# A change to a kernel

A Trainium2 kernel in raw Bass. Each change is traced through the code before it is run; then its result is given, and at the end why.

## The inputs

From the reference program:

~~~python
kernel_name = 'mk_conv_preact_d4_conv_nchw64_r2_ce2bee'
~~~

The reference program's inputs, by name, type and shape:

~~~text
x: float32 [4, 32, 96, 96]
L0_conv_w_qkv: float32 [96, 32]
L0_conv_rel_h: float32 [1, 14, 1, 4]
L0_conv_rel_w: float32 [1, 1, 14, 4]
L1_conv_offset_w: float32 [18, 32, 3, 3]
L1_conv_offset_b: float32 [18]
L1_conv_mask_w: float32 [9, 32, 3, 3]
L1_conv_mask_b: float32 [9]
L1_conv_dcn_w: float32 [32, 32, 3, 3]
L2_conv_w1: float32 [32, 32, 16, 16, 2]
L2_conv_w2: float32 [32, 32, 16, 16, 2]
L2_conv_lin1_w: float32 [1024, 128]
L2_conv_lin1_b: float32 [128]
L2_conv_lin2_w: float32 [128, 32]
L2_conv_lin2_b: float32 [32]
L3_conv_w_hidden: float32 [192, 32, 1, 1]
L3_conv_b_hidden: float32 [192]
L3_conv_w_dw: float32 [192, 1, 3, 3]
L3_conv_b_dw: float32 [192]
L3_conv_w_out: float32 [32, 64, 1, 1]
L3_conv_b_out: float32 [32]
~~~

## The kernel

This version passes the check below. Parts that the changes do not touch are left out, as marked.

~~~python
from contextlib import ExitStack, contextmanager
import numpy as np
import concourse.bass as bass
from concourse import mybir
F=mybir.dt.float32; ALU=mybir.AluOpType; ACT=mybir.ActivationFunctionType; AX=mybir.AxisListType
B, C, H, W = 4, 32, 96, 96
P = B * C
NPIX = H * W
ds = bass.ds
XPARTS = 6
@contextmanager
def when(eng, flag):
# ... lines 13 to 17 left out
def stage_norm(nc, name, x_sb, xpad, pad, far=None, x_dram=None, loads=(), zeroed=None, blocks=()):
    wide = xpad.shape[2]
    with ExitStack() as ctx:
        stats = ctx.enter_context(nc.sbuf_tensor(name + "_stats", [P, 18, 6], F))
        agg = ctx.enter_context(nc.sbuf_tensor(name + "_agg", [P, 8], F))
        var_ready = ctx.enter_context(nc.semaphore(name + "_var_ready"))
        root_ready = ctx.enter_context(nc.semaphore(name + "_root_ready"))
# ... lines 25 to 30 left out
        block = ctx.enter_context(nc.Block())
        mean, var, std, rstd, t = (agg[:, k:k + 1] for k in range(5))
        @block.gpsimd
        def _(pool):
            with when(pool, far):
                if zeroed is not None:
                    nc.gpsimd.memset(zeroed, 0.0).then_inc(zeros_done, 1)
                nc.gpsimd.memset(xpad[:, 0:pad, :], 0.0)
                nc.gpsimd.memset(xpad[:, H + pad:, :], 0.0)
                nc.gpsimd.memset(xpad[:, pad:H + pad, 0:pad], 0.0)
                nc.gpsimd.memset(xpad[:, pad:H + pad, W + pad:wide], 0.0)
        @block.sync
        def _(sp):
            with when(sp, far):
                if x_dram is not None:
                    for k in range(XPARTS):
                        part = slice(k * NPIX // XPARTS, (k + 1) * NPIX // XPARTS)
                        sp.dma_start(x_sb[:, part], x_dram[:, part]).then_inc(x_in[k], 16)
                for to, source in loads:
                    sp.dma_start(to, source).then_inc(const_in, 16)
                if blocks:
                    sp.wait_ge(zeros_done, 1)
                for to, source in blocks:
                    sp.dma_start(to, source).then_inc(const_in, 16)
                if len(loads) + len(blocks) > 0:
                    sp.wait_ge(const_in, 16 * (len(loads) + len(blocks)))
# ... lines 57 to 82 left out
        def _(act):
            with when(act, far):
                act.wait_ge(var_ready, 1)
                nc.scalar.activation(std, var, ACT.Sqrt).then_inc(root_ready, 1)
BLK, HALO, HEADS = 8, 3, 4
# ... lines 88 to 94 left out
def wait(eng, s, w, k, c):
    if isinstance(w, int):
        if k * w + c > 0:
            eng.wait_ge(s, k * w + c)
    else:
        eng.wait_ge(s, w * k + c)
NROW = W // BLK
# ... lines 102 to 104 left out
def stage_attention(nc, x_dram, x_sb, wqkvT, rel, halves, headmask, ident_d, q_dram, v_dram):
    PADDED = H + 2 * HALO
    VGROUP = 4 * P
    NVG = -(-PADDED * PADDED // VGROUP)
    XROWS = -(-NVG * VGROUP // PADDED)
    with ExitStack() as outer:
        sb = lambda n, s, dt=F: outer.enter_context(nc.sbuf_tensor("at_" + n, s, dt))
        xp = sb("xp", [P, XROWS, PADDED])
        kp = sb("kp", [P, PADDED, PADDED])
        wbd = sb("wbd", [P, 3, P])
        relc = sb("relc", [P, WIN])
        relhw = sb("relhw", [P, WIN, WIN])
        half = sb("half", [P, 2])
        hm = sb("hm", [P, HEADS])
        ident = sb("ident", [P, P])
        stage_norm(nc, "gn0", x_sb, xp, HALO, x_dram=x_dram,
# ... lines 121 to 147 stand in the diff
                                        half[:, 0:1], None, ALU.mult).then_inc(keys_out, 1)
# ... lines 149 to 209 stand in the diff
            qhalf = [sbc(f"qhalf{i}", [P, HALFROW, Q64]) for i in range(2)]
            kw = [sbc(f"kw{i}", [P, NK]) for i in range(2)]
            qw = [sbc(f"qw{i}", [P, HEADS, Q64]) for i in range(2)]
            vs = [sbc(f"vs{i}", [HK, 2, P]) for i in range(VSRING)]
# ... lines 214 to 244 left out
            def _(sp):
# ... lines 246 to 250 left out
                def values(w):
                    y0, x0 = corner(w // NROW, w % NROW)
                    if w >= VSRING:
                        sp.wait_ge(pv_done, w + 1 - VSRING)
                    if w >= 2:
                        sp.wait_ge(v_loaded[w % 2], 32 * (w // 2))
                    image = v_dram[0:PADDED * PADDED, :].rearrange("(y x) c -> y x c", y=PADDED)
                    for c in range(2):
                        sp.dma_start(vs[w % VSRING][:, c, :], image[y0 + WIN // 2 * c:y0 + WIN // 2 * (c + 1), x0:x0 + WIN, :]).then_inc(v_loaded[w % 2], 16)
# ... lines 260 to 267 left out
            def _(pool):
# ... lines 269 to 284 left out
                def step(w, gy, x):
# ... lines 286 to 295 left out
            def _(dve):
# ... lines 297 to 319 left out
                def step(w, gy, x):
# ... lines 321 to 335 left out
            def _(act):
# ... lines 337 to 348 left out
                def step(w, gy, x):
# ... lines 350 to 359 left out
            def _(pe):
# ... lines 361 to 390 left out
                def step(w, g, i):
# ... lines 392 to 411 left out
def host_consts():
    p = np.arange(P)
    return dict(
        halves=np.stack([(p % D < D // 2), (p % D >= D // 2)], 1).astype(np.float32),
        headmask=((p % C)[:, None] // D == np.arange(HEADS)[None]).astype(np.float32),
        ident=np.eye(P, dtype=np.float32))
I32 = mybir.dt.int32
U32 = mybir.dt.uint32
TAPS = 9
TR = 8
NSTRIP, TPS = H // TR, TR * W // P
UNITS = TPS * B
EDGE = 2
TY, TX = H + 2 * EDGE, 112
TROWS = TY - 1
ENTRY = 4 * C
GROWS = 9
RING = 4
def stage_deform_far(nc, x_sb, convw, biasr, coord, base_ix, dcn, ident_d, xn_d, table, x_save, far):
    with ExitStack() as ctx:
        restored = ctx.enter_context(nc.semaphore("df_restored"))
        block = ctx.enter_context(nc.Block())
        @block.sync
        def _(sp):
            with when(sp, far):
                sp.dma_start(x_sb[:, :], x_save).then_inc(restored, 16)
                sp.wait_ge(restored, 16)
    LOADS = 16 * 3 * B
    with ExitStack() as outer:
        sb = lambda n, s, dt=F: outer.enter_context(nc.sbuf_tensor("df_" + n, s, dt))
        ident = sb("ident", [P, P])
# ... lines 443 to 447 left out
        with ExitStack() as ctx:
            xp = ctx.enter_context(nc.sbuf_tensor("df_xp", [P, TY, TX], F))
            stage_norm(nc, "gnf", x_sb, xp, EDGE, far)
            sem = lambda n: ctx.enter_context(nc.semaphore("dt_" + n))
            rows = [ctx.enter_context(nc.sbuf_tensor(f"dt_rows{i}", [P, GROWS + 1, TX], F)) for i in range(2)]
            stage = [ctx.enter_context(nc.sbuf_tensor(f"dt_stage{i}", [TX, GROWS, B, 2, C], F)) for i in range(2)]
            zeros = ctx.enter_context(nc.sbuf_tensor("dt_zeros", [1, 64], F))
# ... lines 455 to 487 left out
            def _(pool):
                with when(pool, far):
                    nc.gpsimd.memset(zeros[:, :], 0.0).then_inc(zeros_ready, 1)
                    pool.wait_ge(loaded, 16 * 6)
                    nc.gpsimd.tensor_tensor(base[:, :, :, :].rearrange("p u a k -> p u (a k)"), base[:, :, :, :].rearrange("p u a k -> p u (a k)"),
                                            bias[:, 0:18].unsqueeze(1).broadcast_to([P, UNITS, 18]), ALU.add)
# ... lines 494 to 548 left out
        with ExitStack() as ctx:
            sem = lambda n: ctx.enter_context(nc.semaphore("df_" + n))
            sbc = lambda n, s, dt=F: ctx.enter_context(nc.sbuf_tensor("df_" + n, s, dt))
# ... lines 552 to 617 left out
                    def mix(s, u):
                        t, b = u // B, u % B
                        wait(pe, turned_sb, s, UNITS, u + 1)
                        if b == 0:
                            wait(pe, added, s, TPS, t - 1)
                        for k in range(TAPS):
                            mm = nc.tensor.matmul(ops[t % 2][C * b:C * b + C, 0:P], wd[:, k, :], gts[u % 2][:, k, :],
                                                  start=(k == 0), stop=(k == TAPS - 1))
                        mm.then_inc(mixed, 1)
# ... lines 627 to 655 left out
            def _(pool):
                with when(pool, far):
                    def strip(s, i, first, last):
                        wait(pool, coords_ready, s, 1, 1)
                        for u in range(UNITS):
                            wait(pool, turned, s, UNITS, u + 1 - RING)
                            pool.sem_inc(slot_free, 1)
                            for k in range(TAPS):
                                pool.indirect_dma_start(gat[u % RING][:, k, :, :].rearrange("p a c -> p (a c)"), None, table,
                                                        bass.IndirectOffsetOnAxis(ap=ixu[i][:, u, k:k + 1], axis=0)
                                                        ).then_inc(gathered[u % RING], 16)
                    strips(pool, strip)
# ... lines 668 to 764 left out
        var_ready = ctx.enter_context(nc.semaphore(name + "_var_ready"))
        root_ready = ctx.enter_context(nc.semaphore(name + "_root_ready"))
        step_done = ctx.enter_context(nc.semaphore(name + "_step_done"))
        const_in = ctx.enter_context(nc.semaphore(name + "_const_in"))
        block = ctx.enter_context(nc.Block())
        mean, var, std, rstd, t = (agg[:, k:k + 1] for k in range(5))
        @block.sync
        def _(sp):
            for to, source in loads:
                sp.dma_start(to, source).then_inc(const_in, 16)
            sp.wait_ge(const_in, 16 * len(loads))
# ... lines 776 to 794 left out
        def _(act):
            act.wait_ge(var_ready, 1)
            nc.scalar.activation(std, var, ACT.Sqrt).then_inc(root_ready, 1)
def stage_deform_near(nc, x_sb, convw, convb, sel, bars, dcn, shifts, caps, ident_d, image, pixels, map_d, corner_d, x_save, far):
    with ExitStack() as ctx:
        sb = lambda n, s, dt=F: ctx.enter_context(nc.sbuf_tensor("dn_" + n, s, dt))
        sem = lambda n: ctx.enter_context(nc.semaphore("dn_" + n))
        psum = lambda n, s: ctx.enter_context(nc.psum_tensor("dn_" + n, s, F))
# ... lines 803 to 809 left out
        ident = sb("ident", [P, P])
# ... lines 811 to 828 left out
        mix = [[sb(f"mix{i}_{b}", [PATCH, COLS]) for b in range(B)] for i in range(2)]
# ... lines 830 to 833 left out
        mps = [psum(f"mps{b}", [P, 512]) for b in range(B)]
        sps = psum("sps", [P, 512])
        ops = psum("ops", [P, 512])
        cps = psum("cps", [P, 512])
        rps = psum("rps", [P, 512])
        zeroed, chunk_ready, saved = sem("zeroed"), sem("chunk_ready"), sem("saved")
# ... lines 840 to 847 left out
        block = ctx.enter_context(nc.Block())
# ... lines 849 to 1042 left out
        def _(act):
# ... lines 1044 to 1050 left out
            def distance_y(j):
                act.wait_ge(rep_in, 16 * (j + 1))
                rows = hat_y.rearrange("p (r n) -> p r n", r=DR)
                for c in range(3):
                    part = rows[:, c:DR:3, :]
# ... lines 1056 to 1116 left out
        def _(pool):
            def scale(j):
# ... lines 1119 to 1138 left out
        def _(dve):
# ... lines 1140 to 1160 left out
            def keep(s):
                t, k = divmod(s, DSTEPS)
                dve.wait_ge(sample_done, s + 1)
                if k == 0 and t >= 2:
                    dve.wait_ge(contracted, t - 1)
                nc.vector.tensor_copy(sampled[t % 2][:, :, :, 4 * k:4 * k + 4],
                                      sps[:, 0:COLS].rearrange("p (t m j) -> p t m j", t=TAPS, j=4)).then_inc(mix_dve, 1)
# ... lines 1168 to 1210 left out
def host_l1d(ow, ob, mw, mb, dw):
# ... lines 1212 to 1238 left out
    py = np.arange(DR)
# ... lines 1240 to 1252 left out
    return dict(convw=convw.reshape(3 * C, 3, C), convb=bias.reshape(P, 1), caps=caps.reshape(P, 1), sel=sel, bars=bars.reshape(STACK - DATA, -1),
                dcnbd=wd.reshape(P, 2 + B, C), shifts=UNIT * shifts.reshape(NROWS, 7))
KX, KY = 32, 16
M1 = M2 = 4
L1_IN, HIDN = C * M1 * M2 * 2, 128
FW = 2 * KY + 2 * M2
NG = 4
# ... lines 1260 to 1265 stand in the diff
        sb = lambda n, s, dt=F: outer.enter_context(nc.sbuf_tensor("fo_" + n, s, dt))
        ident = sb("ident", [P, P])
        fw = sb("fw", [W, FW])
        fh = sb("fh", [H, 2, 2 * KX])
        ch = sb("ch", [H, 2, 2 * M1])
# ... lines 1271 to 1286 stand in the diff
            sbc = lambda n, s, dt=F: ctx.enter_context(nc.sbuf_tensor("ff_" + n, s, dt))
            psum = lambda n, s: ctx.enter_context(nc.psum_tensor("ff_" + n, s, F))
            stats = sbc("stats", [P, 18, 6])
            agg = sbc("agg", [P, 8])
            rows = [sbc(f"rows{i}", [P, LRows, W]) for i in range(2)]
            xt = [sbc(f"xt{i}", [W, LRows, P]) for i in range(2)]
# ... lines 1293 to 1299 stand in the diff
            mean, var, std, rstd, t = (agg[:, k:k + 1] for k in range(5))
            G8 = H // LRows
# ... lines 1302 to 1308 stand in the diff
                    w = (w1, w2)[g // 2]
# ... lines 1310 to 1323 stand in the diff
                    nc.vector.bn_stats(stats[:, k, :], x_sb[:, k * 512:(k + 1) * 512]).then_inc(step, 1)
                dve.wait_ge(step, 18)
                nc.vector.bn_aggr(agg[:, 0:2], stats[:, :, :]).then_inc(step, 1)
                dve.wait_ge(step, 19)
                nc.vector.tensor_scalar(var, var, 1e-5, None, ALU.add).then_inc(var_ready, 1)
                dve.wait_ge(root_ready, 1)
                nc.vector.reciprocal(rstd, std).then_inc(step, 1)
                dve.wait_ge(step, 20)
                nc.vector.tensor_tensor(t, rstd, rstd, ALU.mult).then_inc(step, 1)
                dve.wait_ge(step, 21)
                nc.vector.tensor_tensor(t, t, var, ALU.mult).then_inc(step, 1)
                dve.wait_ge(step, 22)
                nc.vector.tensor_scalar(t, t, -0.5, 1.5, ALU.mult, ALU.add).then_inc(step, 1)
                dve.wait_ge(step, 23)
                nc.vector.tensor_tensor(rstd, rstd, t, ALU.mult).then_inc(step, 1)
                dve.wait_ge(step, 24)
                def normalise(g, s):
                    wait(dve, turned, g, 1, -1)
                    nc.vector.tensor_scalar(rows[s][:, :, :].rearrange("p r c -> p (r c)"), x_sb[:, ds(g * (LRows * W), LRows * W)],
                                            mean, rstd, ALU.subtract, ALU.mult).then_inc(rows_ready, 1)
                def keep(g, s):
                    wait(dve, turned, g, 1, 1)
                    wait(dve, y_done, g, 1, -1)
                    nc.vector.tensor_copy(xt[s][:, :, :].rearrange("p r n -> p (r n)"), tps[s][0:W, :, :].rearrange("p k n -> p (k n)")).then_inc(xt_ready, 1)
# ... lines 1348 to 1364 left out
            def _(act):
                act.wait_ge(var_ready, 1)
                nc.scalar.activation(std, var, ACT.Sqrt).then_inc(root_ready, 1)
                def keep(g, s):
                    wait(act, y_done, g, 1, 1)
                    nc.scalar.copy(y[:, :, ds(g * LRows, LRows)], yps[s][:, 0:LRows * FW].rearrange("p (r f) -> p f r", r=LRows)).then_inc(y_sb, 1)
# ... lines 1371 to 1379 left out
            def _(pe):
# ... lines 1381 to 1415 left out
                for k in range(KY):
                    pe.wait_ge(yt_sb, (2 * k + 1) // 4 + 1)
                    for part in range(2):
                        mm = nc.tensor.matmul(zps[k // 8][:, 64 * (k % 8):64 * (k % 8) + 64], yt[:, 2 * k + part, :], fh[:, part, :],
                                              start=(part == 0), stop=(part == 1))
# ... lines 1421 to 1423 left out
                for k in range(M2):
                    for part in range(2):
                        mm = nc.tensor.matmul(yps[0][:, 8 * k:8 * k + 8], yt[:, 2 * KY + M2 * part + k, :], ch[:, part, :],
                                              start=(part == 0), stop=(part == 1))
                mm.then_inc(z_done, 1)
        with ExitStack() as ctx:
# ... lines 1430 to 1479 stand in the diff
                                   ops[q % 2][:, 0:4 * H].rearrange("p (y r h) -> p h y r", y=2, r=2)).then_inc(g_sb, 1)
                for q in range(H // 4):
                    act.wait_ge(gturned, q + 1)
                    if q >= 2:
                        act.wait_ge(back, q - 1)
# ... lines 1485 to 1516 stand in the diff
                dve.wait_ge(c_ready, 1)
                for q in range(H // 4):
                    dve.wait_ge(back, q + 1)
                    xv = x_sb[:, 4 * W * q:4 * W * q + 4 * W]
# ... lines 1521 to 1549 stand in the diff
                    for j in range(4):
                        mm = nc.tensor.transpose(tps[q % 2][0:2 * KX, P * j:P * j + P], z2[:, 4 * q + j, :, :].rearrange("p r k -> p (r k)"), ident[:, :])
                    mm.then_inc(oturned, 1)
                for q in range(KY // 2):
                    pe.wait_ge(ot_sb, q // 2 + 1)
                    if q >= 2:
                        pe.wait_ge(g_sb, q - 1)
                    for j in range(2):
                        mm = nc.tensor.matmul(ops[q % 2][:, 2 * H * j:2 * H * j + 2 * H], ot[:, 2 * q + j, :], ih[:, :], start=True, stop=True)
                    mm.then_inc(g_done, 1)
                pe.wait_ge(g_sb, KY // 2)
                pe.wait_ge(ot_sb, KY // 4)
                def turn(q):
                    if q >= 2:
                        pe.wait_ge(gt_sb, q - 1)
                    nc.tensor.transpose(tps[q % 2][:, 0:P], g[:, 4 * q:4 * q + 4, :, :].rearrange("p h y r -> p (h y r)"), ident[:, :]).then_inc(gturned, 1)
                def along_width(q):
# ... lines 1567 to 1569 left out
                    nc.tensor.matmul(ops[q % 2][:, 0:4 * W], gt[q % 2][:, 0, :], iw[:, :, :].rearrange("p a w -> p (a w)"), start=True, stop=True).then_inc(back, 1)
# ... lines 1571 to 1575 left out
def host_l2():
# ... lines 1577 to 1604 left out
    cw = cft(W, np.arange(M2).astype(f8))
    fw[:, 2 * KY:2 * KY + M2], fw[:, 2 * KY + M2:] = cw.real, cw.imag
    kx = np.concatenate([np.arange(16), np.arange(H - 16, H)])
    h = np.arange(H)
    t = 2 * np.pi * ((h[:, None] * kx[None]) % H) / H
    fh = np.zeros((H, 2, KX, 2))
# ... lines 1611 to 1613 left out
    ch = np.zeros((H, 2, M1, 2))
    ch[:, 0, :, 0], ch[:, 0, :, 1] = cc.real, cc.imag
    ch[:, 1, :, 0], ch[:, 1, :, 1] = -cc.imag, cc.real
    ih = np.zeros((2, KX, 2, H))
# ... lines 1618 to 1623 stand in the diff
    iw = np.zeros((4, KY * 2, 4, W))
    for a in range(4):
        iw[a, :, a] = i1.reshape(KY * 2, W)
    r = dict(fw=fw, fh=fh.reshape(H, 2, 2 * KX), ch=ch.reshape(H, 2, 2 * M1), ih=ih.reshape(2 * KX, 2 * H), iw=iw.reshape(P, 4, W))
    return {k: np.ascontiguousarray(v).astype(np.float32) for k, v in r.items()}
EDGE1 = 1
HID = 2 * C
# ... lines 1631 to 1634 left out
def stage_fftconv(nc, x_sb, whid, wdw, bdw, whv, dwv, wout, bout, ones_d, dft_d, out):
    with ExitStack() as outer:
        sb = lambda n, s, dt=F: outer.enter_context(nc.sbuf_tensor("fc_" + n, s, dt))
# ... lines 1638 to 1645 left out
        xp = sb("xp", [P, H + 2, W + 2])
        stage_norm(nc, "gn3", x_sb, xp, 1,
                   loads=((wk[:, :, :], wdw), (wtmp[:, :], whid), (bd[:, :], bdw), (wv[:, :, :], whv), (tap[:, :], dwv), (bo[:, :], bout), (dft[:, :, :], dft_d)),
                   zeroed=wo[:, :, :], blocks=[(wo[HID * (b % 2):HID * (b % 2) + HID, b // 2, C * b:C * b + C], wout) for b in range(B)])
        with ExitStack() as ctx:
            sem = lambda n: ctx.enter_context(nc.semaphore("fc_" + n))
            sbc = lambda n, s, dt=F: ctx.enter_context(nc.sbuf_tensor("fc_" + n, s, dt))
            psum = lambda n, s: ctx.enter_context(nc.psum_tensor("fc_" + n, s, F))
# ... lines 1654 to 1663 left out
            hps = psum("hps", [P, 512])
            ops = psum("ops", [P, 512])
# ... lines 1666 to 1670 left out
            out_done, x_done, stored = sem("out_done"), sem("x_done"), sem("stored")
# ... lines 1672 to 1683 left out
            def _(pool):
                for i in range(2):
                    nc.gpsimd.memset(hv[i][:, :, :, 0:1], 0.0).then_inc(edges, 1)
                    nc.gpsimd.memset(hv[i][:, :, :, W + 1:W + 2], 0.0).then_inc(edges, 1)
                nc.gpsimd.memset(hv[0][:, :, 0:1, 1:W + 1], 0.0).then_inc(edges, 1)
                pool.wait_ge(tapped, 2 * TAPS * (NSTRIP - 2))
                nc.gpsimd.memset(hv[1][:, :, TR + 1:TR + 2, 1:W + 1], 0.0).then_inc(edges, 1)
# ... lines 1691 to 1714 left out
            def _(act):
# ... lines 1716 to 1725 left out
                def hidden(s, i, u):
                    a, h = u % 2, u // 2
                    if not there(s):
                        return
                    wait(act, hidden_done, s, 4, u + 1)
                    if u == 0:
                        wait(act, tapped, s, 2 * TAPS, -2 * TAPS)
                    first = 1 if isinstance(s, int) and s == 0 and h == 0 else 0
                    rows = 4 if isinstance(s, int) and s == NSTRIP - 1 and h == 1 else 5
                    nc.scalar.activation(hv[i][:, a, 5 * h + first:5 * h + rows, 1:W + 1],
                                         hps[:, first * W:rows * W].rearrange("p (r c) -> p r c", c=W),
                                         ACT.Identity, bias=tap[:, TAPS + 1:TAPS + 2]).then_inc(hidden_sb, 1)
# ... lines 1738 to 1755 left out
            def _(dve):
                def taps(s, i, ts):
                    if not there(s):
                        return
                    for t in ts:
                        dy, dx = t // 3, t % 3
                        for a in range(2):
# ... lines 1763 to 1768 left out
                            at = hv[i][:, a, dy:dy + TR, dx:dx + W]
                            to = vsb[i][:, a, :].rearrange("p (r c) -> p r c", c=W)
# ... lines 1771 to 1815 left out
            def _(pe):
# ... lines 1817 to 1833 left out
                def hidden(s, u, then=None):
                    a, h = u % 2, u // 2
                    if then is not None:
                        may_forward(s + (-2), then)
                    if not there(s):
                        return
                    wait(pe, hidden_sb, s, 4, u)
                    nc.tensor.matmul(hps[:, 0:5 * W], wv[:, a, :], xp[:, ds(s * TR + 5 * h, 5), 1:W + 1], start=True, stop=True).then_inc(hidden_done, 1)
# ... lines 1842 to 1951 left out
        lin2=i["L2_conv_lin2_w"], b2=np.tile(i["L2_conv_lin2_b"], B)[:, None],
# ... lines 1953 to 1961 left out
~~~

## The check

Each version is built for the chip and then run in the instruction-level simulator with its race detector on. The run must end, and the outputs must be finite and agree with the reference within bounds. A version can fail by a data race, a semaphore race, a deadlock, NaN or inf, wrong values, a read of memory that it has not written, or a refusal by the build. The simulator fills memory that was never written with NaN and refuses most reads of bytes that still belong to an earlier tile.

## Change 1, to the kernel above

~~~diff
--- before.py
+++ after.py
@@ -121,27 +121,36 @@
                    loads=((relc[:, :], rel), (half[:, :], halves), (hm[:, :], headmask), (ident[:, :], ident_d)),
                    zeroed=wbd[:, :, :], blocks=[(wbd[C * b:C * b + C, :, C * b:C * b + C], wqkvT) for b in range(B)])
         with ExitStack() as ctx:
-            sem = lambda n: ctx.enter_context(nc.semaphore("ap_" + n))
+            projection_sems = []
+            def sem(n):
+                projection_sems.append(nc.alloc_semaphore("ap_" + n))
+                return projection_sems[-1]
             ps = [ctx.enter_context(nc.psum_tensor(f"ap_ps{i}", [P, 512], F)) for i in range(4)]
             vps = [ctx.enter_context(nc.psum_tensor(f"ap_vps{i}", [P, 512], F)) for i in range(2)]
             vrow = [ctx.enter_context(nc.sbuf_tensor(f"ap_vrow{i}", [P, 4, P], F)) for i in range(2)]
             qrow = [ctx.enter_context(nc.sbuf_tensor(f"ap_qrow{i}", [P, NROW, Q64], F)) for i in range(2)]
             keys_done, keys_out, queries_done, queries_out = sem("keys_done"), sem("keys_out"), sem("queries_done"), sem("queries_out")
-            stored = [sem("stored0"), sem("stored1")]
+            q_stored, v_stored = [sem("q_stored0"), sem("q_stored1")], [sem("v_stored0"), sem("v_stored1")]
             values_done, values_out = sem("values_done"), sem("values_out")
             block = ctx.enter_context(nc.Block())
-            KROWS = PADDED // 3
+            KPAIRS = PADDED // 6
+            ROUNDS = max(KPAIRS, NVG)
             @block.sync
             def _(sp):
-                with sp.Fori(0, NROW // 2) as i:
-                    for s in range(2):
-                        sp.wait_ge(queries_out, i * 4 + (2 * s + 2))
-                        sp.dma_start(q_dram[:, ds(i * 2 + s, 1), :, :].rearrange("p y x q -> p (y x) q"), qrow[s][:, :, :]).then_inc(stored[s], 16)
-                for g in range(NVG):
+                def store_queries(i):
+                    sp.wait_ge(queries_out, 2 * i + 2)
+                    sp.dma_start(q_dram[:, i, :, :].rearrange("p x q -> p (x q)"), qrow[i % 2][:, :, :].rearrange("p x q -> p (x q)")).then_inc(q_stored[i % 2], 16)
+                def store_values(g):
                     sp.wait_ge(values_out, g + 1)
-                    sp.dma_start(v_dram[g * VGROUP:(g + 1) * VGROUP, :].rearrange("(a p) c -> p a c", a=4), vrow[g % 2][:, :, :]).then_inc(stored[g % 2], 16)
+                    sp.dma_start(v_dram[g * VGROUP:(g + 1) * VGROUP, :].rearrange("(a p) c -> p a c", a=4), vrow[g % 2][:, :, :]).then_inc(v_stored[g % 2], 16)
+                for i in range(ROUNDS):
+                    if i < NROW:
+                        store_queries(i)
+                    if i < NVG:
+                        store_values(i)
                 for s in range(2):
-                    sp.wait_ge(stored[s], 16 * (NROW // 2 + (NVG + 1 - s) // 2))
+                    sp.wait_ge(q_stored[s], 16 * (NROW // 2))
+                    sp.wait_ge(v_stored[s], 16 * ((NVG + 1 - s) // 2))
             @block.vector
             def _(dve):
                 nc.vector.tensor_scalar(relhw[:, :, :], relc[:, :].unsqueeze(2).broadcast_to([P, WIN, WIN]),
@@ -149,61 +158,57 @@
                 dve.wait_ge(keys_out, 1)
                 nc.vector.scalar_tensor_tensor(relhw[:, :, :], relc[:, :].unsqueeze(1).broadcast_to([P, WIN, WIN]),
                                                half[:, 1:2], relhw[:, :, :], ALU.mult, ALU.add)
-                with dve.Fori(0, KROWS // 2) as i:
-                    for s in range(2):
-                        dve.wait_ge(keys_done, i * 2 + s + 1)
-                        nc.vector.tensor_copy(kp[:, ds(i * 6 + 3 * s, 3), :],
-                                              ps[s][:, 0:3 * PADDED].rearrange("p (r c) -> p r c", r=3)).then_inc(keys_out, 1)
+                for k in range(2 * KPAIRS):
+                    dve.wait_ge(keys_done, k + 1)
+                    nc.vector.tensor_copy(kp[:, 3 * k:3 * k + 3, :], ps[k % 2][:, 0:3 * PADDED].rearrange("p (r c) -> p r c", r=3)).then_inc(keys_out, 1)
             @block.scalar
             def _(act):
-                def half_row(i, r, h, j):
-                    act.wait_ge(queries_done, i * 4 + (2 * r + h + 1))
-                    if h == 0 and j is not None:
-                        wait(act, stored[r], j, 16, 0)
-                    nc.scalar.activation(qrow[r][:, :, 32 * h:32 * h + 32].rearrange("p x (r c) -> p x r c", r=4),
+                def half_row(i, h):
+                    act.wait_ge(queries_done, 2 * i + h + 1)
+                    if h == 0 and i >= 2:
+                        act.wait_ge(q_stored[i % 2], 16 * (i // 2))
+                    nc.scalar.activation(qrow[i % 2][:, :, 32 * h:32 * h + 32].rearrange("p x (r c) -> p x r c", r=4),
                                          ps[2 + h][:, 0:4 * W].rearrange("p (r x c) -> p x r c", r=4, x=NROW),
                                          ACT.Copy, scale=D ** -0.5).then_inc(queries_out, 1)
-                for r in range(2):
-                    for h in range(2):
-                        half_row(0, r, h, None)
-                with act.Fori(1, NROW // 2) as i:
-                    for r in range(2):
-                        for h in range(2):
-                            half_row(i, r, h, i)
-                for g in range(NVG):
+                def values(g):
                     act.wait_ge(values_done, g + 1)
                     if g >= 2:
-                        act.wait_ge(stored[g % 2], 16 * (NROW // 2 + g // 2))
+                        act.wait_ge(v_stored[g % 2], 16 * (g // 2))
                     nc.scalar.copy(vrow[g % 2][:, :, :].rearrange("p a c -> p (a c)"), vps[g % 2][:, :]).then_inc(values_out, 1)
+                for i in range(ROUNDS):
+                    if i < NROW:
+                        half_row(i, 0)
+                        half_row(i, 1)
+                    if i < NVG:
+                        values(i)
             @block.tensor
             def _(pe):
-                def key_rows(i, s):
-                    wait(pe, keys_out, i, 2, s)
-                    nc.tensor.matmul(ps[s][:, 0:3 * PADDED], wbd[:, 1, :], xp[:, ds(i * 6 + 3 * s, 3), :],
-                                     start=True, stop=True).then_inc(keys_done, 1)
-                def query_rows(i, s):
-                    wait(pe, queries_out, i, 2, s - 1)
-                    nc.tensor.matmul(ps[2 + s][:, 0:4 * W], wbd[:, 0, :],
-                                     xp[:, ds(i * 8 + (HALO + 4 * s), 4), HALO:HALO + W],
-                                     start=True, stop=True).then_inc(queries_done, 1)
-                def both(i):
-                    for s in range(2):
-                        key_rows(i, s)
-                        query_rows(i, s)
-                both(0)
-                with pe.Fori(1, NROW) as i:
-                    both(i)
-                with pe.Fori(NROW, KROWS // 2) as i:
-                    for s in range(2):
-                        key_rows(i, s)
-                pixels = xp[:, :, :].rearrange("p r c -> p (r c)")
-                for g in range(NVG):
+                def key_rows(k):
+                    if k >= 2:
+                        pe.wait_ge(keys_out, k)
+                    nc.tensor.matmul(ps[k % 2][:, 0:3 * PADDED], wbd[:, 1, :], xp[:, 3 * k:3 * k + 3, :], start=True, stop=True).then_inc(keys_done, 1)
+                def query_rows(i, h):
+                    if i >= 1:
+                        pe.wait_ge(queries_out, 2 * i + h - 1)
+                    o = BLK * i + HALO + 4 * h
+                    nc.tensor.matmul(ps[2 + h][:, 0:4 * W], wbd[:, 0, :], xp[:, o:o + 4, HALO:HALO + W], start=True, stop=True).then_inc(queries_done, 1)
+                def values(g):
                     if g >= 2:
                         pe.wait_ge(values_out, g - 1)
+                    pixels = xp[:, :, :].rearrange("p r c -> p (r c)")
                     for a in range(4):
                         o = g * VGROUP + a * P
                         mm = nc.tensor.matmul(vps[g % 2][:, P * a:P * a + P], pixels[:, o:o + P], wbd[:, 2, :], start=True, stop=True)
                     mm.then_inc(values_done, 1)
+                for i in range(ROUNDS):
+                    for h in range(2):
+                        if i < KPAIRS:
+                            key_rows(2 * i + h)
+                        if i < NROW:
+                            query_rows(i, h)
+                    if i < NVG:
+                        values(i)
+        nc.clear_and_free_semaphores(projection_sems)
         with ExitStack() as ctx:
             sem = lambda n: ctx.enter_context(nc.semaphore("at_" + n))
             sbc = lambda n, s, dt=F: ctx.enter_context(nc.sbuf_tensor("at_" + n, s, dt))
@@ -1260,6 +1265,8 @@
 GX = KX // NG
 MODES = GX * KY
 ZM = NG * B * 2
+JG = 2 * M1 * M2 // NG
+KH = GX // 2
 LRows = 8
 def stage_fourier(nc, x_sb, fw_d, fh_d, ch_d, ih_d, iw_d, w1, w2, lin1, b1, lin2, b2, ident_d):
     with ExitStack() as outer:
@@ -1271,16 +1278,15 @@
         ih = sb("ih", [2 * KX, 2 * H])
         iw = sb("iw", [P, 4, W])
         wts = sb("wts", [P, C, GX, KY * 2])
-        l1w = sb("l1w", [C, 2 * M1 * M2, HIDN])
+        l1w = sb("l1w", [P, JG, HIDN])
         b1s = sb("b1s", [HIDN, 1])
         l2w = sb("l2w", [HIDN, C])
         b2s = sb("b2s", [P, 1])
         y = sb("y", [P, FW, H])
         yt = sb("yt", [H, FW, P])
         z = sb("z", [P, KX, KY, 2])
-        zi = sb("zi", [P, B, GX, KY * 2])
         flat = sb("flat", [P, M1, M2, 2])
-        fl = sb("fl", [C, B, 2 * M1 * M2])
+        zst = sb("zst", [P, 2, GX, KY, NG, B, 2])
         corr = sb("corr", [P, 1])
         with ExitStack() as ctx:
             sem = lambda n: ctx.enter_context(nc.semaphore("ff_" + n))
@@ -1293,7 +1299,7 @@
             tps = [psum(f"tps{i}", [P, 2, 512]) for i in range(2)]
             yps = [psum(f"yps{i}", [P, 512]) for i in range(2)]
             zps = [psum(f"zps{i}", [P, 512]) for i in range(2)]
-            loaded_first, loaded, moved, root_ready, var_ready, step = sem("loaded_first"), sem("loaded"), sem("moved"), sem("root_ready"), sem("var_ready"), sem("step")
+            loaded_first, loaded, root_ready, var_ready, step = sem("loaded_first"), sem("loaded"), sem("root_ready"), sem("var_ready"), sem("step")
             rows_ready, turned, xt_ready, y_done, y_sb = sem("rows_ready"), sem("turned"), sem("xt_ready"), sem("y_done"), sem("y_sb")
             yturned, yt_sb, z_done, z_sb = sem("yturned"), sem("yt_sb"), sem("z_done"), sem("z_sb")
             block = ctx.enter_context(nc.Block())
@@ -1302,7 +1308,7 @@
             @block.sync
             def _(sp):
                 loads = [(ident[:, :], ident_d), (fw[:, :], fw_d), (fh[:, :, :], fh_d), (ch[:, :, :], ch_d), (ih[:, :], ih_d),
-                         (iw[:, :, :], iw_d), (l1w[:, :, :], lin1.rearrange("(c j) n -> c j n", c=C)), (b1s[:, :], b1), (l2w[:, :], lin2), (b2s[:, :], b2)]
+                         (iw[:, :, :], iw_d), (b1s[:, :], b1), (l2w[:, :], lin2), (b2s[:, :], b2)]
                 for k, (dst, src) in enumerate(loads):
                     sp.dma_start(dst, src).then_inc(loaded_first if k < 4 else loaded, 16)
                 for g in range(NG):
@@ -1310,14 +1316,12 @@
                     k0 = GX * (g % 2)
                     sp.dma_start(wts[C * g:C * g + C, :, :, :].rearrange("i o k y -> i o (k y)"),
                                  w[:, :, k0:k0 + GX, :, :].rearrange("i o k y r -> i o (k y r)")).then_inc(loaded, 16)
-                sp.wait_ge(loaded, 160)
-                sp.wait_ge(z_sb, 3)
-                for b in range(B):
-                    for g in range(NG):
-                        sp.dma_start(zi[C * g:C * g + C, b, :, :].rearrange("i k y -> i (k y)"),
-                                     z[C * b:C * b + C, GX * g:GX * g + GX, :, :].rearrange("i k y r -> i (k y r)")).then_inc(moved, 16)
-                    sp.dma_start(fl[:, b, :], flat[C * b:C * b + C, :, :, :].rearrange("c a b r -> c (a b r)")).then_inc(moved, 16)
-                sp.wait_ge(moved, 16 * B * (NG + 1))
+                for g in range(NG):
+                    sp.dma_start(l1w[C * g:C * g + C, :, :], lin1.rearrange("(c j) n -> c j n", c=C)[:, JG * g:JG * g + JG, :]).then_inc(loaded, 16)
+                sp.wait_ge(loaded, 16 * (5 + 2 * NG))
+            @block.gpsimd
+            def _(pool):
+                nc.gpsimd.memset(zst[:, :, :, :, :, :, :], 0.0)
             @block.vector
             def _(dve):
                 for k in range(18):
@@ -1430,50 +1434,57 @@
             sem = lambda n: ctx.enter_context(nc.semaphore("fb_" + n))
             sbc = lambda n, s, dt=F: ctx.enter_context(nc.sbuf_tensor("fb_" + n, s, dt))
             psum = lambda n, s: ctx.enter_context(nc.psum_tensor("fb_" + n, s, F))
-            wst = [sbc(f"wst{i}", [P, C, KY, 2]) for i in range(2)]
-            zst = [sbc(f"zst{i}", [P, 2, KY, NG, B, 2]) for i in range(2)]
-            o = sbc("o", [C, B, NG, GX, KY * 2])
+            fls = sbc("fls", [P, JG, B])
+            o = sbc("o", [P, 2, 512])
             hb = sbc("hb", [HIDN, B])
             g = sbc("g", [P, H, KY, 2])
             z2 = sbc("z2", [P, KY, 2, KX])
             ot = sbc("ot", [2 * KX, KY, P])
             gt = [sbc(f"gt{i}", [P, 4, P]) for i in range(2)]
+            pp = psum("pp", [P, 4, 512])
             mps = [psum(f"mps{i}", [P, 512]) for i in range(2)]
             hps = psum("hps", [P, 512])
             cps = psum("cps", [P, 512])
-            tps = [psum(f"tps{i}", [P, 512]) for i in range(2)]
-            ops = [psum(f"ops{i}", [P, 512]) for i in range(2)]
-            staged, mixed, o_sb, moved = sem("staged"), sem("mixed"), sem("o_sb"), sem("moved")
+            tps, ops = mps, [hps, cps]
+            grouped, fl_dve, fl_act = sem("grouped"), sem("fl_dve"), sem("fl_act")
+            staged_dve, staged_act, mixed, o_dve, o_act, returned = sem("staged_dve"), sem("staged_act"), sem("mixed"), sem("o_dve"), sem("o_act"), sem("returned")
             h_done, h_ready, c_done, c_ready = (sem(n) for n in ("h_done", "h_ready", "c_done", "c_ready"))
-            sorted_, oturned, ot_sb, g_done, g_sb = sem("sorted"), sem("oturned"), sem("ot_sb"), sem("g_done"), sem("g_sb")
+            sorted_dve, sorted_act, oturned, ot_sb, g_done, g_sb = sem("sorted_dve"), sem("sorted_act"), sem("oturned"), sem("ot_sb"), sem("g_done"), sem("g_sb")
             gturned, gt_sb, back, added = sem("gturned"), sem("gt_sb"), sem("back"), sem("added")
-            zeroed, zstaged, mix_begun = sem("zeroed"), sem("zstaged"), sem("mix_begun")
             block = ctx.enter_context(nc.Block())
-            @block.sync
-            def _(sp):
-                sp.wait_ge(o_sb, NG * GX)
-                for b in range(B):
-                    sp.dma_start(z[C * b:C * b + C, :, :, :].rearrange("i k y r -> i (k y r)"),
-                                 o[:, b, :, :, :].rearrange("i q k y -> i (q k y)")).then_inc(moved, 16)
-                sp.wait_ge(moved, 16 * B)
-            @block.gpsimd
-            def _(pool):
-                for i in range(2):
-                    nc.gpsimd.memset(zst[i][:, :, :, :, :, :], 0.0).then_inc(zeroed, 1)
+            HALFZ = 2 * KH * KY
+            def modes(q, h):
+                return pp[C * q:C * q + C, :, HALFZ * h:HALFZ * h + HALFZ].rearrange("p b (n r) -> p n b r", r=2)
+            def blocks(q, h, part):
+                return zst[C * q:C * q + C, part, KH * h:KH * h + KH, :, q, :, :].rearrange("p k y b r -> p (k y) b r")
+            def back_sorted(h, c):
+                return (z2[:, c:KY:4, :, 4 * KH * h:4 * KH * h + 4 * KH],
+                        pp[:, c, HALFZ * h:HALFZ * h + HALFZ].rearrange("p (q m r) -> p m r q", m=KY // 4, r=2))
             @block.scalar
             def _(act):
-                def stage(k, s):
-                    wait(act, mixed, k, 1, -1)
-                    nc.scalar.copy(wst[s][:, :, :, :].rearrange("p o y r -> p o (y r)"), wts[:, :, ds(k, 1), :].rearrange("p o k y -> p o (k y)")).then_inc(staged, 1)
-                stage(0, 0)
-                stage(1, 1)
-                with act.Fori(1, GX // 2) as h:
-                    stage(h * 2, 0)
-                    stage(h * 2 + 1, 1)
+                def stage(h):
+                    act.wait_ge(grouped, 1)
+                    for q in (2, 3):
+                        to, v = blocks(q, h, 1), modes(q, h)
+                        nc.scalar.copy(blocks(q, h, 0), v).then_inc(staged_act, 1)
+                        nc.scalar.activation(to[:, :, :, 0], v[:, :, :, 1], ACT.Copy, scale=-1.0).then_inc(staged_act, 1)
+                        nc.scalar.copy(to[:, :, :, 1], v[:, :, :, 0]).then_inc(staged_act, 1)
+                def keep(h):
+                    act.wait_ge(mixed, h + 1)
+                    nc.scalar.copy(o[64:P, h, :], mps[h][64:P, :]).then_inc(o_act, 1)
+                def sort(h):
+                    act.wait_ge(returned, h + 1)
+                    for c in (2, 3):
+                        to, v = back_sorted(h, c)
+                        nc.scalar.copy(to, v).then_inc(sorted_act, 1)
+                stage(0)
+                nc.scalar.copy(fls[64:P, :, :], pp[64:P, :, 2 * HALFZ:2 * HALFZ + JG].rearrange("p b j -> p j b")).then_inc(fl_act, 1)
+                stage(1)
                 act.wait_ge(h_done, 1)
                 nc.scalar.activation(hb[:, :], hps[:, 0:B], ACT.Gelu, bias=b1s[:, 0:1]).then_inc(h_ready, 1)
-                act.wait_ge(moved, 16 * B)
-                nc.scalar.copy(z2[:, :, :, :], z[:, :, :, :].rearrange("p k y r -> p y r k")).then_inc(sorted_, 1)
+                for h in range(2):
+                    keep(h)
+                    sort(h)
                 for q in range(KY // 2):
                     act.wait_ge(g_done, q + 1)
                     nc.scalar.copy(g[:, :, 2 * q:2 * q + 2, :],
@@ -1485,32 +1496,30 @@
                     nc.scalar.copy(gt[q % 2][:, 0, :], tps[q % 2][:, 0:P]).then_inc(gt_sb, 1)
             @block.vector
             def _(dve):
-                def stage(k, s):
-                    wait(dve, mixed, k, 1, -1)
-                    for q in range(NG):
-                        r = slice(C * q, C * q + C)
-                        v = zi[r, :, ds(k, 1), :].rearrange("p b k (y r) -> p (b k) y r", r=2)
-                        to = zst[s][r, :, :, q, :, :].rearrange("p a y b r -> p a b y r")
-                        nc.vector.tensor_copy(to[:, 0], v).then_inc(zstaged, 1)
-                        nc.vector.tensor_scalar(to[:, 1, :, :, 0], v[:, :, :, 1], -1.0, None, ALU.mult).then_inc(zstaged, 1)
-                        nc.vector.tensor_copy(to[:, 1, :, :, 1], v[:, :, :, 0]).then_inc(zstaged, 1)
-                def keep(k, s):
-                    wait(dve, mixed, k, 1, 1)
-                    for q in range(NG):
-                        nc.vector.tensor_copy(o[:, :, q, ds(k, 1), :].rearrange("p b k (y r) -> p (b k) y r", r=2),
-                                              mps[s][0:C, :].rearrange("p (y q b r) -> p q b y r", y=KY, q=NG, r=2)[:, q]).then_inc(o_sb, 1)
-                dve.wait_ge(zeroed, 2)
-                stage(0, 0)
-                stage(1, 1)
-                keep(0, 0)
-                with dve.Fori(0, GX // 2 - 1) as h:
-                    stage(h * 2 + 2, 0)
-                    keep(h * 2 + 1, 1)
-                    stage(h * 2 + 3, 1)
-                    keep(h * 2 + 2, 0)
-                keep(GX - 1, 1)
-                dve.wait_ge(c_done, 1)
-                nc.vector.tensor_tensor(corr[:, :], cps[:, 0:1], b2s[:, :], ALU.add).then_inc(c_ready, 1)
+                def stage(h):
+                    dve.wait_ge(grouped, 1)
+                    for q in (0, 1):
+                        to, v = blocks(q, h, 1), modes(q, h)
+                        nc.vector.tensor_copy(blocks(q, h, 0), v).then_inc(staged_dve, 1)
+                        nc.vector.tensor_scalar(to[:, :, :, 0], v[:, :, :, 1], -1.0, None, ALU.mult).then_inc(staged_dve, 1)
+                        nc.vector.tensor_copy(to[:, :, :, 1], v[:, :, :, 0]).then_inc(staged_dve, 1)
+                def keep(h):
+                    dve.wait_ge(mixed, h + 1)
+                    nc.vector.tensor_copy(o[0:64, h, :], mps[h][0:64, :]).then_inc(o_dve, 1)
+                def sort(h):
+                    dve.wait_ge(returned, h + 1)
+                    for c in (0, 1):
+                        to, v = back_sorted(h, c)
+                        nc.vector.tensor_copy(to, v).then_inc(sorted_dve, 1)
+                stage(0)
+                nc.vector.tensor_copy(fls[0:64, :, :], pp[0:64, :, 2 * HALFZ:2 * HALFZ + JG].rearrange("p b j -> p j b")).then_inc(fl_dve, 1)
+                stage(1)
+                for h in range(2):
+                    keep(h)
+                    if h == 1:
+                        dve.wait_ge(c_done, 1)
+                        nc.vector.tensor_tensor(corr[:, :], cps[:, 0:1], b2s[:, :], ALU.add).then_inc(c_ready, 1)
+                    sort(h)
                 for q in range(KY // 4):
                     dve.wait_ge(oturned, q + 1)
                     nc.vector.tensor_copy(ot[:, 4 * q:4 * q + 4, :].rearrange("p y n -> p (y n)"), tps[q % 2][0:2 * KX, :]).then_inc(ot_sb, 1)
@@ -1521,29 +1530,71 @@
                     nc.vector.scalar_tensor_tensor(xv, ops[q % 2][:, 0:4 * W], corr[:, 0:1], xv, ALU.add, ALU.add).then_inc(added, 1)
             @block.tensor
             def _(pe):
-                def mix(k, s):
-                    wait(pe, staged, k, 1, 1)
-                    wait(pe, zstaged, k, 3 * NG, 3 * NG)
-                    wait(pe, o_sb, k, NG, -NG)
-                    pe.sem_inc(mix_begun, 1)
-                    for m in range(KY):
+                def group():
+                    for d in range(NG):
+                        for b in range(B):
+                            q = (b + d) % NG
+                            mm = nc.tensor.matmul(pp[C * q:C * q + C, b, 0:2 * HALFZ], ident[C * b:C * b + C, C * b:C * b + C],
+                                                  z[C * b:C * b + C, GX * q:GX * q + GX, :, :].rearrange("i k y r -> i (k y r)"),
+                                                  start=True, stop=True)
+                    mm.then_inc(grouped, 1)
+                def group_flat():
+                    coeffs = flat[:, :, :, :].rearrange("p a b r -> p (a b r)")
+                    for d in range(NG):
+                        for b in range(B):
+                            q = (b + d) % NG
+                            nc.tensor.matmul(pp[C * q:C * q + C, b, 2 * HALFZ:2 * HALFZ + JG], ident[C * b:C * b + C, C * b:C * b + C],
+                                                  coeffs[C * b:C * b + C, JG * q:JG * q + JG], start=True, stop=True)
+                def mix(k):
+                    if k % KH == 0:
+                        pe.wait_ge(staged_dve, 6 * (k // KH + 1))
+                        pe.wait_ge(staged_act, 6 * (k // KH + 1))
+                    for m in range(KY // 4):
+                        at = 128 * (k % KH) + ZM * m
                         for part in range(2):
-                            mm = nc.tensor.matmul(mps[s][0:C, ZM * m:ZM * m + ZM], wst[s][:, :, m, part],
-                                                  zst[s][:, part, m, :, :, :], start=(part == 0), stop=(part == 1))
-                    mm.then_inc(mixed, 1)
-                mix(0, 0)
-                mix(1, 1)
-                with pe.Fori(1, GX // 2) as h:
-                    mix(h * 2, 0)
-                    mix(h * 2 + 1, 1)
-                for j in range(2 * M1 * M2):
-                    mm = nc.tensor.matmul(hps[:, 0:B], l1w[:, j, :], fl[:, :, j], start=(j == 0), stop=(j == 2 * M1 * M2 - 1))
-                mm.then_inc(h_done, 1)
-                pe.wait_ge(h_ready, 1)
-                for b in range(B):
-                    mm = nc.tensor.matmul(cps[C * b:C * b + C, 0:1], l2w[:, :], hb[:, b:b + 1], start=True, stop=True)
-                mm.then_inc(c_done, 1)
-                pe.wait_ge(sorted_, 1)
+                            for c in range(4):
+                                y = 4 * m + c
+                                mm = nc.tensor.matmul(mps[k // KH][C * c:C * c + C, at:at + ZM], wts[:, :, k, 2 * y + part],
+                                                      zst[:, part, k, y, :, :, :], start=(part == 0), stop=(part == 1))
+                    if k % KH == KH - 1:
+                        mm.then_inc(mixed, 1)
+                def hidden():
+                    pe.wait_ge(fl_dve, 1)
+                    pe.wait_ge(fl_act, 1)
+                    for j in range(JG):
+                        mm = nc.tensor.matmul(hps[:, 0:B], l1w[:, j, :], fls[:, j, :], start=(j == 0), stop=(j == JG - 1))
+                    mm.then_inc(h_done, 1)
+                def correct():
+                    pe.wait_ge(h_ready, 1)
+                    for b in range(B):
+                        mm = nc.tensor.matmul(cps[C * b:C * b + C, 0:1], l2w[:, :], hb[:, b:b + 1], start=True, stop=True)
+                    mm.then_inc(c_done, 1)
+                def bring_back(h):
+                    pe.wait_ge(o_dve, h + 1)
+                    pe.wait_ge(o_act, h + 1)
+                    if h == 1:
+                        pe.wait_ge(sorted_dve, 2)
+                        pe.wait_ge(sorted_act, 2)
+                    for d in range(4):
+                        for c in range(4):
+                            b = (c + d) % B
+                            mm = nc.tensor.matmul(pp[C * b:C * b + C, c, HALFZ * h:HALFZ * h + HALFZ], ident[C * c:C * c + C, C * c:C * c + C],
+                                                  o[C * c:C * c + C, h, :].rearrange("p (n q b r) -> p q n b r", q=NG, b=B, r=2)[:, :, :, b, :],
+                                                  start=True, stop=True)
+                    mm.then_inc(returned, 1)
+                group_flat()
+                group()
+                for k in range(GX):
+                    mix(k)
+                    if k == 1:
+                        hidden()
+                    if k == KH + 1:
+                        correct()
+                        bring_back(0)
+                bring_back(1)
+                pe.wait_ge(sorted_dve, 4)
+                pe.wait_ge(sorted_act, 4)
+                pe.wait_ge(c_ready, 1)
                 for q in range(KY // 4):
                     if q >= 2:
                         pe.wait_ge(ot_sb, q - 1)
@@ -1618,6 +1669,7 @@
     ih[0, :, 0], ih[0, :, 1] = np.cos(t).T, np.sin(t).T
     ih[1, :, 0], ih[1, :, 1] = -np.sin(t).T, np.cos(t).T
     ih /= H
+    ih = ih[:, np.arange(KX).reshape(NG, 2, KH).transpose(1, 0, 2).ravel()]
     c = np.where(ky == 0, 1.0, 2.0) / W
     i1 = np.zeros((KY, 2, W))
     i1[:, 0], i1[:, 1] = c[:, None] * np.cos(th).T, -c[:, None] * np.sin(th).T
~~~

### Trace

1. The diff, hunk by hunk.
   - Projections (attention): semaphores come from `nc.alloc_semaphore`, with one `nc.clear_and_free_semaphores` after the context. `stored` splits into `q_stored` and `v_stored`. Device loops become Python rounds that interleave keys (`ps[0..1]`), queries (`ps[2..3]`) and values (`vps`).
   - Constants `JG`, `KH`.
   - Fourier outer buffers: `l1w` becomes [P,8,128], `zi` and `fl` go, and `zst` [P,2,8,16,4,4,2] comes.
   - First Fourier block: `moved` and its DMAs go, `l1w` loads come in four parts, and Pool zeroes `zst`.
   - Second block: `pp` (4 banks) is added, `tps` aliases `mps`, `ops` aliases `hps`/`cps`. Grouping, mixing and returning run on PE, staging on DVE and ACT.
   - `host_l2`: the kx axis of `ih` is permuted.

2. Projection counts. PADDED=102, so KPAIRS=17, NVG=ceil(10404/512)=21, ROUNDS=21, NROW=12.
   - Keys: `keys_out` gets 1 from the `relhw` multiply, so copy k raises it to k+2. `key_rows(k)` reuses `ps[k%2]` and needs copy k-2, which is value k; the line is `pe.wait_ge(keys_out, k)`. The last is k=33, rows 99..101.
   - Queries: (i,h) needs half-row (i-1,h), number 2i+h-1, as written. At i=11, h=1 the rows are 95..98, inside xp.

3. Can a slot be overwritten before its store lands?
   - `half_row(2,0)` waits `q_stored[0]` ≥ 16, so row 0 has landed. At i=11 it waits `q_stored[1]` ≥ 80, which covers rows 1,3,5,7,9.
   - `values(20)` waits `v_stored[0]` ≥ 160, ten stores. Final waits are 96 for each query slot and 176 and 160 for values: 11 even groups, 10 odd ones.
   - The Trainium skill warns that two DMAs in flight on one semaphore make a partial count ambiguous. Here store i+2 cannot issue until ACT has seen the full count for store i, so one per semaphore is in flight.

4. Deadlock in the rounds? PE round i waits only on copies of round i-1 or earlier, or on the preceding value slot (`values_out` ≥ g-1). ACT round i waits on PE work of round i and on stores of round i-2. SP waits on ACT of the same round. Rounds 17..20 contain values alone. No wait points forward.

5. Semaphore clearing: can a clear meet a live wait? Final stores are awaited by SP inside the block, and the clear stands after the context that holds the block has exited, the same place where the context-managed semaphores were released. Every increment except those of the last two key copies has an awaited or earlier consumer. How the builder orders the clear against the next block is not printed. Nothing printed shows a conflict, but this remains a residual risk.

6. First Fourier block. Nine loads: four go to `loaded_first`, five to `loaded`; four weights and four `l1w` parts add eight. 16*(5+8)=208, as the wait says. `l1w[32g+c, j]` receives row 32c+8g+j of `lin1`. The `zst` memset carries no increment; is it ordered before the next block's writes? The pad memsets of `stage_norm` likewise rely on the end of their block before PE reads `xp`, so the passing program depends on that boundary completing Pool work. `z` and `flat` are also consumed only after that boundary, which replaces the removed `z_sb` wait.

7. Space. `zst` is 8192*4=32 KiB. `zi` frees 4 KiB and `l1w` 12 KiB. The large residents are x_sb 36, wts 32, zst 32, yt 20, y 15, then z, l1w, and in the second block g 12, ot 8, o 4, z2 4, gt 4: about 175 KiB, well below 208. PSUM: pp 4 + mps 2 + hps + cps = 8 banks exactly.

8. `group` and `group_flat`. HALFZ=2*4*16=128. `group` writes columns 0:256 and `group_flat` 256:264 of bank b. Every (q,b) pair occurs over d. Row tile is b and the bank is b, so different row tiles never share a bank; the skill requires that of concurrent row tiles. Does the later start=True damage the flat values? It clears bits, not data, and those groups are closed. `grouped` sits on the last matmul; the Trainium skill states matmuls complete in program order, so `fls` reads are covered too.

9. Staging. `modes(q,h)` is [32,64,4,2], with n=(k,y) of the half. `blocks` merges k (stride 512) and y (stride 32, count 16), which is regular. Three free dimensions each. DVE takes quadrants 0,1 and ACT 2,3 of the same banks, so no bank × quadrant is shared. Each engine adds 6 per half; `mix(0)` waits 6 and `mix(4)` waits 12. Off-diagonal `zst` is zero from the memset.

10. Mixing. `at` tops out at 128*3+32*3=480, ending at 512. In one m, part 0 opens c=0..3 in four different quadrants and part 1 closes them. Does one start wipe another's bits? Zero regions are bank × quadrant, and the next start in quadrant c comes only after its part 1. Part 1 pairs the imaginary weight with (-im, re), the complex product.

11. `hidden`: the sum over (q,c) partitions and j covers c*32+8q+j on both operands. It waits `fl_dve` and `fl_act`. `correct` waits `h_ready`; ACT reaches Gelu after its second stage, which needs only `grouped`. No cycle.

12. Returning. `keep(h)` splits `mps[h]` by quadrants 0-1 and 2-3. PE then writes the other mps bank. `bring_back(0)` at k=5 overwrites pp columns 0:128: all 12 stagings of each engine were awaited at k=4 and the `fls` copies at k=1. It puts row tile c in bank c. `sort` gives DVE banks 0,1 and ACT 2,3. `bring_back(1)` targets the same banks while `sort(0)` might read; `pe.wait_ge(sorted_dve, 2)` and its ACT twin close that. DVE's order keep0, sort0, keep1, corr, sort1 needs `mixed` 2, which follows `bring_back(0)` on PE, and `c_done`, which precedes it.

13. Index order. The returned columns are (q, kk, m, r); the sort regards them as (16, 4, 2), so kx position is 16h+4q+kk and y is 4m+c, matching `c:KY:4`. The true kx is 8q+4h+kk. `reshape(4,2,4).transpose(1,0,2)` puts exactly that at 16h+4q+kk on axis 1 of `ih` [2,KX,2,H]. Agreement.

14. Aliases. Transposes into `mps` follow `o_dve`, `o_act` ≥ 2. `ops[0]`=hps was read by Gelu before `h_ready`. `ops[1]`=cps is read by `corr`; PE's `wait_ge(c_ready, 1)` guards it. `sorted_*` ≥ 4 covers both halves of z2.

15. Weighing. No fault is found. The riskiest new access is `bring_back(1)` into pp banks still read by `sort(0)`, closed by the two `sorted` waits of 2. The unseen ordering of the bulk semaphore clear is the main remaining doubt. The forecast is that the version passes.

Verdict before the run: it passes the check (chance of passing: 82 in 100).

### Result

The version failed with a semaphore race.

~~~text
SemaphoreRace: PE (I-3832) waits for semaphore $120 at_keys_ready >= 2 but is not ordered after Pool (I-636) (cleared it to 0), which can make it false again: on hardware the wait may pass before that, after it, or never.
~~~

## Why change 1 failed

Another version passed the same check. Against the failing version (the hunks that bear on the fault; 6 others are left out):

~~~diff
--- before.py
+++ after.py
@@ -121,10 +121,7 @@
                    loads=((relc[:, :], rel), (half[:, :], halves), (hm[:, :], headmask), (ident[:, :], ident_d)),
                    zeroed=wbd[:, :, :], blocks=[(wbd[C * b:C * b + C, :, C * b:C * b + C], wqkvT) for b in range(B)])
         with ExitStack() as ctx:
-            projection_sems = []
-            def sem(n):
-                projection_sems.append(nc.alloc_semaphore("ap_" + n))
-                return projection_sems[-1]
+            sem = lambda n: ctx.enter_context(nc.semaphore("ap_" + n))
             ps = [ctx.enter_context(nc.psum_tensor(f"ap_ps{i}", [P, 512], F)) for i in range(4)]
             vps = [ctx.enter_context(nc.psum_tensor(f"ap_vps{i}", [P, 512], F)) for i in range(2)]
             vrow = [ctx.enter_context(nc.sbuf_tensor(f"ap_vrow{i}", [P, 4, P], F)) for i in range(2)]
@@ -208,7 +205,6 @@
                             query_rows(i, h)
                     if i < NVG:
                         values(i)
-        nc.clear_and_free_semaphores(projection_sems)
         with ExitStack() as ctx:
             sem = lambda n: ctx.enter_context(nc.semaphore("at_" + n))
             sbc = lambda n, s, dt=F: ctx.enter_context(nc.sbuf_tensor("at_" + n, s, dt))
~~~

`nc.clear_and_free_semaphores(projection_sems)` stands between two blocks. It issues a clear on Pool and gives the `ap_` numbers back. The next context allocates its `at_` semaphores, and by the message $120 is now `at_keys_ready`; the clear takes only `projection_sems`, so the number it reset was an `ap_` number before. No printed line after the clear makes the other engines wait for Pool, and the message says that PE's wait is not ordered after it. PE can therefore reach its wait for `at_keys_ready >= 2` while Pool (I-636) has still to set that semaphore to 0.

One order goes wrong. A count left by the projections may let the wait pass early. The message shows the deciding rule: a wait must not be left unordered with a clear that can make it false again.

The repair restores `ctx.enter_context(nc.semaphore("ap_" + n))` and deletes the clear line, which cures the fault by removing the unordered clear. The six other hunks are not printed; the message names only this clear and this wait, so they are not needed to explain it.

A chip can be harmed too: the Trainium skill's big-picture page says each engine runs its own instruction stream and synchronizes only through semaphores. Chip: not run.

The trace in hindsight. Step 5 went wrong. It placed the clear after the block, "the same place where the context-managed semaphores were released", treated that as equivalent, and closed with "Nothing printed shows a conflict". Its checks looked backwards, at the projections' own waits and stores. It did say that the order of the clear against the next block is not printed, but it did not follow that up: it never asked which later semaphores could take the freed numbers, or what would hold their users until the clear was done.

The printed lines pointed the other way. The call both clears and frees; `with ExitStack() as ctx:` with `nc.semaphore("at_" + n)` follows directly; and no wait or barrier stands between. A freed number reused there makes the clear an unordered write to a live semaphore. Step 15 named the clear as the main remaining doubt, yet the forecast was a pass.

These figures of the trace recount correctly: the 208 on `loaded`, 80 and 160 on the stores, eight PSUM banks, about 175 KiB, and the `ih` order. The trace named no second fault.

To carry over. When a change clears and frees semaphores between blocks, check that every engine is made to wait for the clear before a later semaphore that may reuse the number is incremented or waited on; the end of the earlier block orders only what came before the clear.
